# A change to a kernel

A Trainium2 kernel in Tile. Each change is traced through the code before it is run; then its result is given, and at the end why.

## The kernel

This version passes the check below. Parts that the changes do not touch are left out, as marked.

~~~python
from contextlib import ExitStack
import concourse.bass as bass
import concourse.tile as tile
from concourse import mybir
from concourse.bass import ts
from concourse.masks import make_identity
from concourse._compat import with_exitstack
F32 = mybir.dt.float32
AF = mybir.ActivationFunctionType
ALU = mybir.AluOpType
AX = mybir.AxisListType
PSUM = bass.MemoryType.PSUM
DRAM = bass.MemoryType.DRAM
P = 128
T = 512
NB = T // P
EPS = 1e-5
NORM_MIN = 1e-12
TOP_K = 6
BIG = 1610612736.0
I32 = mybir.dt.int32
PAD = -1.2345678e33
GONE = -3.0e38
def alive(gen):
    try:
        next(gen)
    except StopIteration:
        return False
    return True
def rounds(k):
    for _ in range(k):
        yield
def beside(gens, gap):
    gens, going, wait = list(gens), [], 0
    while gens or going:
        going = [g for g in going if alive(g)]
        if gens and wait <= 0:
            g = gens.pop(0)
            wait = gap
            if alive(g):
                going.append(g)
        wait -= 1
        if gens or going:
            yield
# ... lines 45 to 65 left out
):
    nc = tc.nc
    L, D = x.shape
    KD = D // P
    DI = w_dt_t.shape[0]
    M = DI // P
    G = M // 2
    NS = a_log.shape[1]
    TAPS = w_conv.shape[1]
    H = TAPS - 1
    SIZES = [T // 2] + [T] * (L // T - 1) + [T // 2]
    NC = len(SIZES)
    AT = [sum(SIZES[:c]) for c in range(NC)]
    E = router_t.shape[1]
    IS = sh_gate_t.shape[1]
    NSH = IS // P
    ID = D
    WT = D + 1
    RW = WT + E
    LANES = 3
    AHEAD = 2
    BANKS = 3
    SLOTS = (L - SIZES[-1]) * TOP_K // P + E - 1
    SLOTS += SLOTS % 2
    DUMMY = float(SLOTS * P)
    QC = -(-SLOTS // P)
    full = [max(0, (AT[c + 1] * TOP_K // P - (E - 1)) // 2 * 2) for c in range(NC - 1)]
    full[NC - 2] = SLOTS
    def blocks(c):
        return SIZES[c] // P
    const = ctx.enter_context(tc.tile_pool(name="const", bufs=1))
    stat = ctx.enter_context(tc.tile_pool(name="stat", bufs=1))
    q1 = ctx.enter_context(tc.tile_pool(name="q1", bufs=1))
    q2 = ctx.enter_context(tc.tile_pool(name="q2", bufs=2))
    dram = ctx.enter_context(tc.tile_pool(name="dram", bufs=2, space=DRAM))
    dr1 = ctx.enter_context(tc.tile_pool(name="dr1", bufs=1, space=DRAM))
    ps_m = ctx.enter_context(tc.tile_pool(name="ps_m", bufs=BANKS, space=PSUM))
    ctx.enter_context(tc.manual_schedule())
    held = [0]
    def room():
        while held[0] >= BANKS:
            yield
    def bank(name):
        held[0] += 1
        return ps_m.tile([P, T], F32, tag="mm", name=name)
    def free():
        held[0] -= 1
    threads = []
    def step():
        threads[:] = [g for g in threads if alive(g)]
    def drain(*gens):
        while any(g in threads for g in gens):
            step()
    ident = const.tile([P, P], F32, tag="ident", name="ident")
    make_identity(nc, ident)
    def normalize(rows, name):
        n = len(rows)
        mv = stat.tile([P, 16, 2], F32, tag="mv", name=f"mv_{name}", bufs=2)[:, :n]
        for b, row in enumerate(rows):
            st = stat.tile([P, 6], F32, tag="bn", name=f"bn_{name}_{b}", bufs=2)
            nc.vector.bn_stats(st, row)
            nc.vector.bn_aggr(mv[:, b, :], st)
        rstd = stat.tile([P, 16], F32, tag="rstd", name=f"rstd_{name}", bufs=2)[:, :n]
        nc.vector.tensor_scalar_add(rstd, mv[:, :, 1], EPS)
        yield
        nc.scalar.activation(rstd, rstd, AF.Sqrt)
        yield
        nc.vector.reciprocal(rstd, rstd)
        shift = stat.tile([P, 16], F32, tag="shift", name=f"shift_{name}", bufs=2)[:, :n]
        nc.vector.scalar_tensor_tensor(
            shift, mv[:, :, 0], -1.0, rstd, ALU.mult, ALU.mult
        )
        yield
        for b, row in enumerate(rows):
            nc.scalar.activation(
                row, row, AF.Identity, bias=shift[:, b : b + 1], scale=rstd[:, b : b + 1]
            )
    def load_expert_constants():
        nc.sync.dma_start(rw, router_t.rearrange("(k p) e -> p k e", p=P))
        nc.sync.dma_start(sbias, score_bias.partition_broadcast(P))
        nc.sync.dma_start(sg_w, sh_gate_t.rearrange("(k p) i -> p k i", p=P))
        nc.sync.dma_start(su_w, sh_up_t.rearrange("(k p) i -> p k i", p=P))
        nc.sync.dma_start(sd_w, sh_down_t.rearrange("(k p) d -> p k d", p=P))
        nc.vector.tensor_scalar_mul(sd_w, sd_w, 0.5)
    rw = const.tile([P, KD, E], F32, tag="rw", name="rw")
    sbias = const.tile([P, E], F32, tag="sbias", name="sbias")
    sg_w = const.tile([P, KD, IS], F32, tag="sg_w", name="sg_w")
    su_w = const.tile([P, KD, IS], F32, tag="su_w", name="su_w")
    sd_w = const.tile([P, NSH, D], F32, tag="sd_w", name="sd_w")
    ones = const.tile([P, P], F32, tag="ones", name="ones")
    nc.vector.memset(ones, 1.0)
    upto = const.tile([P, P], F32, tag="upto", name="upto")
# ... lines 158 to 161 left out
    rows_i = const.tile([P, L // P + 1], I32, tag="rows_i", name="rows_i")
    nc.gpsimd.iota(rows_i, pattern=[[P, L // P + 1]], base=0, channel_multiplier=1)
    place_i = const.tile([P, QC], I32, tag="place_i", name="place_i")
    nc.gpsimd.iota(place_i, pattern=[[P * P, QC]], base=0, channel_multiplier=P)
    place = const.tile([P, QC], F32, tag="place", name="place")
    nc.vector.tensor_copy(place, place_i)
    expert_i = const.tile([P, E], I32, tag="expert_i", name="expert_i")
    nc.gpsimd.iota(expert_i, pattern=[[1, E]], base=0, channel_multiplier=0)
    expert_no = const.tile([P, E], F32, tag="expert_no", name="expert_no")
    nc.vector.tensor_copy(expert_no, expert_i)
    rows_f = const.tile([P, L // P + 1], F32, tag="rows_f", name="rows_f")
    nc.vector.tensor_copy(rows_f, rows_i)
    blank = const.tile([P, RW], F32, tag="blank", name="blank")
    nc.vector.memset(blank, 0.0)
    nc.vector.tensor_copy(blank[:, ID : ID + 1], rows_f[:, L // P : L // P + 1])
    run = const.tile([P, E], F32, tag="run", name="run")
    given = const.tile([P, E], F32, tag="given", name="given")
    done = const.tile([P, E], F32, tag="done", name="done")
    opened = const.tile([P, E], F32, tag="opened", name="opened")
    total = const.tile([P, 2], F32, tag="total", name="total")
    lst = const.tile([P, 2, QC], F32, tag="lst", name="lst")
    for t in (run, given, done, opened, total, lst):
        nc.vector.memset(t, 0.0)
    xs = dr1.tile([(SLOTS + 1) * P, RW], F32, tag="xs", name="xs")
    acc = [dr1.tile([L + P, D], F32, tag=f"acc{i}", name=f"acc_{i}") for i in range(LANES)]
    def bound(c):
        return AT[c + 1] * TOP_K // P + E - 1 if c < NC - 2 else SLOTS + 1
    cleared_for = []
    def blanked(lo, hi, c):
        for j in range(lo, hi, 4):
            k = min(j + 4, hi)
            i = nc.sync.dma_start(
                xs[j * P : k * P, :].rearrange("(j p) f -> p j f", p=P),
                blank.unsqueeze(1).to_broadcast([P, k - j, RW]),
            )
            for v in puts + reads:
                tc.declare_no_dep(i.ins, v, reason="tiles not begun")
            cleared_for.append((c, i.ins))
            yield
    def cleared():
        for i in range(LANES):
            for lo in range(0 if i else L, L + P, T):
                hi = min(lo + T, L + P)
                nc.sync.dma_start(
                    acc[i][lo:hi, :].rearrange("(j p) f -> p j f", p=P),
                    blank[:, :D].unsqueeze(1).to_broadcast([P, (hi - lo) // P, D]),
                )
                yield
    row_of, x1T_of, hms_of, puts_of = {}, {}, {}, {}
    z_done, copied, turned_out = set(), set(), set()
    puts, reads, adds = [], [], []
    def prepare(c):
        nb, Tc = blocks(c), SIZES[c]
        row = row_of[c]
        x1T = q1.tile([P, KD, T], F32, tag="x1T", name=f"x1T_{c}")
        prob = stat.tile([P, NB, E], F32, tag="prob", name=f"prob_{c}")[:, :nb]
        mask = stat.tile([P, NB, E], F32, tag="mask", name=f"mask_{c}")[:, :nb]
        hms = []
        x1T_of[c], hms_of[c] = x1T, hms
        def turned(k):
            yield from room()
            pt = bank(f"pt_{c}_{k}")
            for b in range(nb):
                nc.tensor.transpose(pt[:, ts(b, P)], row[:, b, ts(k, P)], ident)
            yield
            nc.scalar.copy(x1T[:, k, :Tc], pt[:, :Tc])
            free()
        yield from beside([turned(k) for k in range(KD)], 1)
# ... lines 230 to 244 left out
        mx = stat.tile([P, NB], F32, tag="mx", name=f"mx_{c}")[:, :nb]
# ... lines 246 to 251 left out
        sm = stat.tile([P, NB], F32, tag="sm", name=f"sm_{c}")[:, :nb]
# ... lines 253 to 255 left out
        score = stat.tile([P, NB, E + 2], F32, tag="score", name=f"score_{c}")[:, :nb]
        left = stat.tile([P, NB, E + 2], F32, tag="left", name=f"left_{c}")[:, :nb]
        top = stat.tile([P, NB, 8], F32, tag="top", name=f"top_{c}")[:, :nb]
# ... lines 259 to 270 left out
        sm = stat.tile([P, NB], F32, tag="psm", name=f"psm_{c}")[:, :nb]
# ... lines 272 to 274 left out
        nc.vector.tensor_mul(
            row[:, :nb, WT:RW], prob, sm.unsqueeze(2).to_broadcast([P, nb, E])
        )
        if c < NC - 1:
            yield from ranked(c, mask)
        def shared(i):
            yield from room()
            pg = bank(f"spg_{c}_{i}")
            for k in range(KD):
                nc.tensor.matmul(
                    pg[:, :Tc], sg_w[:, k, ts(i, P)], x1T[:, k, :Tc],
                    start=(k == 0), stop=(k == KD - 1),
                )
            yield
            gt = q1.tile([P, T], F32, tag="sg", name=f"sg_{c}_{i}")[:, :Tc]
            nc.scalar.activation(gt, pg[:, :Tc], AF.Tanh, scale=0.5)
            yield
            hm = q2.tile([P, T], F32, tag="shm", name=f"shm_{c}_{i}")[:, :Tc]
            nc.vector.scalar_tensor_tensor(hm, gt, 1.0, pg[:, :Tc], ALU.add, ALU.mult)
            free()
            yield from room()
            pu = bank(f"spu_{c}_{i}")
            for k in range(KD):
                nc.tensor.matmul(
                    pu[:, :Tc], su_w[:, k, ts(i, P)], x1T[:, k, :Tc],
                    start=(k == 0), stop=(k == KD - 1),
                )
            yield
            yield
            nc.vector.tensor_mul(hm, hm, pu[:, :Tc])
            free()
            hms.append(hm)
        for i in range(NSH):
            yield from shared(i)
        if c == NC - 1:
            return
        for h in range(nb // 2):
            yield
            yield from room()
            po = bank(f"spo_{c}_{h}").rearrange("p (b d) -> p b d", d=D)
            for b in range(2):
# ... lines 316 to 322 left out
            base = q1.tile([P, 2, D], F32, tag="base", name=f"base_{c}_{h}")
# ... lines 324 to 332 left out
    def ranked(c, mask):
        nb = blocks(c)
        at = stat.tile([P, NB, 8], I32, tag="at", name=f"at_{c}")[:, :nb]
        def sm_tile(what, shape=None):
            return stat.tile(shape or [P, E], F32, tag=what, name=f"{what}_{c}")
        before = sm_tile("before", [P, NB, E])[:, :nb]
# ... lines 339 to 356 left out
        up, down = sm_tile("up"), sm_tile("down")
        half = (P - 1) / 2.0
        nc.vector.tensor_scalar(up, pc, half, BIG, ALU.add, ALU.add)
        nc.vector.tensor_scalar_add(up, up, -BIG)
        if c < NC - 2:
            nc.vector.tensor_scalar(down, pc, -half, BIG, ALU.add, ALU.add)
            nc.vector.tensor_scalar_add(down, down, -BIG)
        else:
            nc.vector.tensor_copy(down, up)
        new, end, start = sm_tile("new"), sm_tile("end"), sm_tile("start")
# ... lines 367 to 378 left out
        def wide(t):
            return t.unsqueeze(1).to_broadcast([P, nb, E])
# ... lines 381 to 392 left out
        part, fin = sm_tile("part"), sm_tile("fin")
# ... lines 394 to 400 left out
        base, first = sm_tile("base_e"), sm_tile("first")
# ... lines 402 to 419 left out
        def wide_q(t):
            return t.unsqueeze(1).to_broadcast([P, QC, E])
# ... lines 422 to 428 left out
        li = stat.tile([P, 2, QC], I32, tag="li", name=f"li_{c}")
# ... lines 430 to 442 left out
        order = dram.tile([2, QC * P], I32, tag="order", name=f"order_{c}")
# ... lines 444 to 446 left out
    def copies(c, at):
        row, n = row_of[c], 0
        for b in range(blocks(c)):
            for k in range(TOP_K):
# ... lines 451 to 454 left out
                i = nc.gpsimd.indirect_dma_start(
                    out=xs,
                    out_offset=bass.IndirectOffsetOnAxis(ap=at[:, b, k : k + 1], axis=0),
                    in_=row[:, b, :],
                    in_offset=None,
                )
# ... lines 461 to 471 left out
    def behind_puts(ins, c):
# ... lines 473 to 479 left out
        for name in puts_of[c]:
            tc.add_manual_dep(
# ... lines 482 to 485 left out
    def loaded(c, j, weights):
# ... lines 487 to 500 left out
        xt = q2.tile([P, 2, D + 1], F32, tag="xt", name=f"xt_{j}", bufs=3)
        wt = q2.tile([P, 2], F32, tag="wt", name=f"wt_{j}", bufs=8)
        gu, dn = [], []
        for i in range(2):
# ... lines 505 to 515 left out
            t = weights.tile([P, KD, 2 * P], F32, tag="gu", name=f"gu_{j + i}", bufs=6)
# ... lines 517 to 520 left out
            t = weights.tile([P, D], F32, tag="dn", name=f"dn_{j + i}", bufs=8)
            nc.sync.dma_start(t, down_t[bass.ds(e, 1), :, :].rearrange("o p d -> p (o d)"))
            dn.append(t)
        return xt, wt, gu, dn
    def turned_rows(j, xt):
        yield from room()
        pt = bank(f"pt_{j}")
        pt4 = pt.rearrange("p (i k t) -> p i k t", i=2, k=KD)
        for i in range(2):
            for k in range(KD):
                nc.tensor.transpose(pt4[:, i, k, :], xt[:, i, ts(k, P)], ident)
        yield
        xT = q2.tile([P, 2, KD, P], F32, tag="xsT", name=f"xsT_{j}")
        nc.scalar.copy(xT.rearrange("p i k t -> p (i k t)"), pt)
        free()
        no = q2.tile([P, 2], I32, tag="no", name=f"no_{j}", bufs=8)
        nc.scalar.copy(no, xt[:, :, D])
        turned_out.add(j)
        yield
        return xT, no
    def added(j, po, wt, no):
        yt = q2.tile([P, 2, D], F32, tag="yt", name=f"yt_{j}")
        for i in range(2):
            nc.scalar.mul(yt[:, i, :], po[:, i, :], wt[:, i : i + 1])
        free()
        yield
        for i in range(2):
            yield
            a = nc.gpsimd.indirect_dma_start(
                out=acc[(j + i) % LANES],
                out_offset=bass.IndirectOffsetOnAxis(ap=no[:, i : i + 1], axis=0),
                in_=yt[:, i, :],
                in_offset=None,
                compute_op=ALU.add,
            )
            adds.append(a.ins)
    def pair(j, xt, wt, gu, dn):
        xT, no = yield from turned_rows(j, xt)
        yield from room()
        pg = bank(f"pg_{j}").rearrange("p (h i t) -> p h i t", h=2, i=2)
        for h in range(2):
            for i in range(2):
                for k in range(KD):
                    nc.tensor.matmul(
                        pg[:, h, i, :], gu[i][:, k, ts(h, P)], xT[:, i, k, :],
                        start=(k == 0), stop=(k == KD - 1),
                    )
        yield
        gt = q2.tile([P, 2, P], F32, tag="gt", name=f"gt_{j}")
        nc.scalar.activation(gt, pg[:, 0, :, :], AF.Tanh, scale=0.5)
        yield
        hm = q2.tile([P, 2, P], F32, tag="hm", name=f"hm_{j}")
        nc.vector.scalar_tensor_tensor(gt, gt, 1.0, pg[:, 0, :, :], ALU.add, ALU.mult)
        nc.vector.tensor_mul(hm, gt, pg[:, 1, :, :])
        free()
        yield
        yield from room()
        po = bank(f"po_{j}").rearrange("p (i d) -> p i d", i=2)
        for i in range(2):
            nc.tensor.matmul(po[:, i, :], hm[:, i, :], dn[i], start=True, stop=True)
        yield
        yield from added(j, po, wt, no)
    def tiles(c, gap, js, weights, one):
        while c not in copied:
            yield
        if c == NC - 2:
            yield from rounds(4)
        st, going = {}, []
        for i in range(len(js) + AHEAD if js else 0):
            while i > 2 and i < len(js) and js[i - 3] not in turned_out:
                yield
            if i < len(js):
                st[i] = loaded(c, js[i], weights)
            k = i - AHEAD
            if 0 <= k < len(js):
                g = one(js[k], *st.pop(k))
                going.append(g)
                threads.append(g)
            yield from rounds(gap)
        while any(g in threads for g in going):
            yield
    def stage(c):
        return list(range(full[c - 1] if c else 0, full[c], 2))
    EARLY = 8
    with ExitStack() as c1:
        wp = c1.enter_context(tc.tile_pool(name="w1", bufs=1))
        p1 = c1.enter_context(tc.tile_pool(name="p1", bufs=1))
        p2 = c1.enter_context(tc.tile_pool(name="p2", bufs=2))
        p3 = c1.enter_context(tc.tile_pool(name="p3", bufs=3))
        qw = c1.enter_context(tc.tile_pool(name="qw", bufs=6))
        ps_y = c1.enter_context(tc.tile_pool(name="ps_y", bufs=1, space=PSUM))
        ps_a = c1.enter_context(tc.tile_pool(name="ps_a", bufs=3, space=PSUM))
        x_in = {}
        def load_x(c):
            t = p1.tile([P, NB, D], F32, tag="x", name=f"x_{c}")[:, : blocks(c)]
            nc.sync.dma_start(
                t, x[AT[c] : AT[c] + SIZES[c], :].rearrange("(b p) d -> p b d", p=P)
            )
            x_in[c] = t
        wcv = wp.tile([P, M, TAPS], F32, tag="wcv", name="wcv")
        nc.scalar.dma_start(wcv, w_conv.rearrange("(m p) k -> p m k", p=P))
        load_x(0)
        w_in = wp.tile([P, KD, 2 * DI], F32, tag="w_in", name="w_in")
        w_in_v = w_in_t.rearrange("(k p) o -> p k o", p=P)
        nc.sync.dma_start(w_in[:, :, :DI], w_in_v[:, :, :DI])
        bcv = wp.tile([P, M], F32, tag="bcv", name="bcv")
        bdt = wp.tile([P, M], F32, tag="bdt", name="bdt")
# ... lines 628 to 630 left out
        aneg = wp.tile([P, M, NS], F32, tag="aneg", name="aneg")
        nc.scalar.dma_start(aneg, a_log.rearrange("(m p) n -> p m n", p=P))
        w_bc = wp.tile([P, M, 2 * NS], F32, tag="w_bc", name="w_bc")
        nc.sync.dma_start(w_bc, w_bc_t.rearrange("(k p) o -> p k o", p=P))
        w_dt = wp.tile([P, M, DI], F32, tag="w_dt", name="w_dt")
        nc.sync.dma_start(w_dt, w_dt_t.rearrange("(k p) o -> p k o", p=P))
        nc.sync.dma_start(w_in[:, :, DI:], w_in_v[:, :, DI:])
        w_out = wp.tile([P, M, D], F32, tag="w_out", name="w_out")
        nc.sync.dma_start(w_out, w_out_t.rearrange("(k p) o -> p k o", p=P))
        taps = wp.tile([P, M, TAPS, P], F32, tag="taps", name="taps")
# ... lines 641 to 643 left out
        xin = wp.tile([P, M, H + T], F32, tag="xin", name="xin")
        nc.vector.memset(xin[:, :, :H], 0.0)
        hlast = wp.tile([P, NS, M], F32, tag="hlast", name="hlast")
# ... lines 647 to 650 left out
        def front(c, gap):
            nb, Tc = blocks(c), SIZES[c]
            xT = p2.tile([P, KD, T], F32, tag="xT", name=f"xT_{c}")
            xT_of[c] = xT
            def turned(k):
                yield from room()
                pt = bank(f"pxt_{c}_{k}")
                for b in range(nb):
                    nc.tensor.transpose(pt[:, ts(b, P)], x_in[c][:, b, ts(k, P)], ident)
                yield
                nc.scalar.copy(xT[:, k, :Tc], pt[:, :Tc])
                free()
# ... lines 663 to 669 left out
            u = p2.tile([P, M, T], F32, tag="u", name=f"u_{c}")[:, :, :Tc]
# ... lines 671 to 710 left out
            bc = p2.tile([2 * NS, T], F32, tag="bc", name=f"bc_{c}", bufs=1)[:, :Tc]
            nc.scalar.copy(bc, pb[: 2 * NS, :])
            free()
            dt = p2.tile([P, M, T], F32, tag="dt", name=f"dt_{c}")[:, :, :Tc]
            e = p1.tile([P, M, T], F32, tag="e", name=f"e_{c}")[:, :, :Tc]
            dt_of[c] = dt
            def stepped(m):
# ... lines 718 to 730 left out
                w = q1.tile([P, T], F32, tag="sg", name=f"w_{c}_{m}")[:, :Tc]
# ... lines 732 to 738 left out
            bcd = dram.tile([2 * NS, T], F32, tag="bcd", name=f"bcd_{c}")[:, :Tc]
# ... lines 740 to 749 left out
        def gate(c):
            while c - 1 not in z_done and c:
                yield
            z = p1.tile([P, NB, DI], F32, tag="z", name=f"z_{c}")[:, : blocks(c)]
            z_of[c] = z
            def projected(b):
                yield from room()
                pz = bank(f"pz_{c}_{b}")
                for k in range(KD):
                    nc.tensor.matmul(
                        pz, xT_of[c][:, k, ts(b, P)], w_in[:, k, DI:],
                        start=(k == 0), stop=(k == KD - 1),
                    )
                yield
                nc.scalar.copy(z[:, b, :], pz)
                free()
            yield from beside([projected(b) for b in range(blocks(c))], 2)
        def last_gate():
            yield from gate(NC - 1)
            yield
            nc.scalar.activation(z_of[NC - 1], z_of[NC - 1], AF.Silu)
            gated.add(NC - 1)
        def tail(c):
            nb = blocks(c)
            row = q1.tile([P, NB, RW], F32, tag="row", name=f"row_{c}")
            row_of[c] = row
            nc.sync.dma_start(
                row[:, :nb, :D],
                x[AT[c] : AT[c] + SIZES[c], :].rearrange("(b p) d -> p b d", p=P),
            )
            while (c, G - 1) not in multiplied:
                yield
            z = z_of[c]
            def turned(b, gts):
                yield from room()
                pg = bank(f"pgt_{c}_{b}")
                for k in range(M):
                    nc.tensor.transpose(pg[:, ts(k, P)], z[:, b, ts(k, P)], ident)
                yield
                gt = q2.tile([P, T], F32, tag="shm", name=f"gyt_{c}_{b}")
                nc.scalar.copy(gt, pg)
                free()
                gts[b] = gt
            for h in range(nb // 2):
                gts = {}
                yield from beside([turned(b, gts) for b in (2 * h, 2 * h + 1)], 1)
                yield
                yield from room()
                po = bank(f"px1_{c}_{h}").rearrange("p (b d) -> p b d", d=D)
                for b in range(2):
                    for k in range(M):
                        nc.tensor.matmul(
                            po[:, b, :], gts[2 * h + b][:, ts(k, P)], w_out[:, k, :],
                            start=(k == 0), stop=(k == M - 1),
                        )
                if h == nb // 2 - 1:
                    z_done.add(c)
                yield
                yield
                part = row[:, 2 * h : 2 * h + 2, :D]
                nc.vector.tensor_add(part, po, part)
                free()
            yield from normalize([row[:, b, :D] for b in range(nb)], f"a{c}")
            yield
            yield from prepare(c)
# ... lines 815 to 818 left out
        PER = G * NS * 2
        def load_bc(s, which):
            if s >= len(units) // 2:
                return
            c, g, n, _ = units[2 * s]
            t = p3.tile(
                [P, T], F32, tag="bc"[which] + "b", name=f"{'bc'[which]}b_{c}_{g}_{n}"
            )[:, : SIZES[c]]
            nc.sync.dma_start(
                t, bcd_of[c][2 * n + which : 2 * n + which + 1, :].partition_broadcast(P)
            )
            (c_of if which else b_of)[s] = t
        def du_at(q):
            if q >= len(units):
                return
            c, g, n, i = units[q]
            du = p3.tile([P, T], F32, tag="du", name=f"du_{q}", bufs=6)[:, : SIZES[c]]
            nc.gpsimd.tensor_mul(du, u_of[c][:, 2 * g + i, :], b_of[q // 2])
            du_of[q] = du
        def exp_at(q):
            if q >= len(units):
                return
            c, g, n, i = units[q]
            m = 2 * g + i
            h = ps_a.tile([P, T], F32, tag="h", name=f"h_{q}")[:, : SIZES[c]]
            nc.scalar.activation(
                h, dt_of[c][:, m, :], AF.Exp, scale=aneg[:, m, n : n + 1]
            )
            h_of[q] = h
        def keep(q):
            c, g, n, i = units[q]
            if c + 1 < NC:
                m = 2 * g + i
                nc.scalar.copy(hlast[:, n, m : m + 1], h_of[q][:, SIZES[c] - 1 : SIZES[c]])
        pending, multiplied = [], set()
        def summed(q):
            c, g, n, i = units[q]
            nb = blocks(c)
            if n == 0 and i == 0:
                y_of[c, g] = [
                    ps_y.tile([P, 2, DI // G], F32, tag=f"y{h}", name=f"y_{c}_{g}_{h}")
                    for h in range(nb // 2)
                ]
            hc = hc_of.pop(q)
            for b in range(nb):
                nc.tensor.matmul(
                    y_of[c, g][b // 2][:, b % 2, ts(i, P)], hc[:, ts(b, P)], ident,
                    start=(n == 0 and i == 0 and b % 2 == 0),
                    stop=(n == NS - 1 and i == 1 and b % 2 == 1),
                    is_transpose=True,
                )
        def multiply(c, g):
            assert c in gated
            for h, y in enumerate(y_of.pop((c, g))):
                part = z_of[c][:, 2 * h : 2 * h + 2, ts(g, DI // G)]
                nc.vector.tensor_mul(part, y, part)
            multiplied.add((c, g))
        pt = bank("warm")
        for _ in range(8):
# ... lines 878 to 880 left out
        first = front(0, 1)
        blanks = blanked(0, bound(0), 0)
        threads.append(first)
        while first in threads:
# ... lines 885 to 900 left out
        for q, (c, g, n, i) in enumerate(units):
            if q % PER == 0:
# ... lines 903 to 909 left out
                if c + 1 < NC:
                    mains.append(front(c + 1, 3))
                else:
                    mains.append(last_gate())
                if 0 < c < NC - 1:
                    ahead = blanked(bound(c - 1), bound(c), c)
                if 2 <= c:
                    late = tiles(c - 2, 4, stage(c - 2), qw, pair)
                    threads.append(late)
                if c == NC - 1:
                    early = tiles(NC - 2, 3, stage(NC - 2)[:EARLY], qw, pair)
                    threads.append(early)
                threads.extend(mains)
            if q % 4 == 0 and 0 < c < NC - 1:
                alive(ahead)
# ... lines 925 to 937 left out
            hc = p3.tile([P, T], F32, tag="hc", name=f"hc_{q}", bufs=6)[:, : SIZES[c]]
# ... lines 939 to 949 left out
            step()
            if q % PER == PER - 6:
                drain(*mains)
            if q % PER == PER - 1 and 0 < c < NC - 1:
                assert not alive(ahead)
        while pending:
            summed(pending.pop(0))
        step()
        multiply(NC - 1, G - 1)
        last_tail = tail(NC - 1)
        threads.append(last_tail)
        drain(last_tail, late, early)
    fw = ctx.enter_context(tc.tile_pool(name="fw", bufs=1))
    f2 = ctx.enter_context(tc.tile_pool(name="f2", bufs=2))
    f3 = ctx.enter_context(tc.tile_pool(name="f3", bufs=3))
    ps_o = ctx.enter_context(tc.tile_pool(name="ps_o", bufs=1, space=PSUM))
    ps_g = ctx.enter_context(tc.tile_pool(name="ps_g", bufs=3, space=PSUM))
    EG = 4
    last = NC - 1
    nb, Tc = blocks(last), SIZES[last]
    row, x1T, hms = row_of[last], x1T_of[last], hms_of[last]
    sums = [ps_o.tile([P, T], F32, tag=f"o{b}", name=f"o_{b}")[:, :D] for b in range(nb)]
    GU = KD * 2 * P
    wall = fw.tile([P, E, GU + D], F32, tag="wall", name="wall")
    def pair_of(j, xt, wt, es, _):
        xT, no = yield from turned_rows(j, xt)
        yield from room()
        pg = bank(f"pg_{j}").rearrange("p (i h t) -> p i h t", h=2, i=2)
        for i in range(2):
            for k in range(KD):
                w = wall[:, bass.ds(es[i], 1), ts(k, 2 * P)].rearrange("p o i -> p (o i)")
                nc.tensor.matmul(
                    pg[:, i].rearrange("p h t -> p (h t)"), xT[:, i, k, :], w,
                    start=(k == 0), stop=(k == KD - 1),
                )
        yield
        gt = f3.tile([P, 2, P], F32, tag="gtr", name=f"gt_{j}")
        nc.scalar.activation(gt, pg[:, :, 0, :], AF.Tanh, scale=0.5)
        yield
        nc.vector.scalar_tensor_tensor(gt, gt, 1.0, pg[:, :, 0, :], ALU.add, ALU.mult)
        nc.vector.tensor_mul(gt, gt, pg[:, :, 1, :])
        free()
        yield
        yield from room()
        pt = bank(f"pht_{j}")
        for i in range(2):
            nc.tensor.transpose(pt[:, ts(i, P)], gt[:, i, :], ident)
        yield
        hT = f3.tile([P, 2, P], F32, tag="hT", name=f"hT_{j}")
        nc.scalar.copy(hT.rearrange("p i t -> p (i t)"), pt[:, : 2 * P])
        free()
        yield
        yield from room()
        po = bank(f"po_{j}").rearrange("p (i d) -> p i d", i=2)
        for i in range(2):
            w = wall[:, bass.ds(es[i], 1), GU:].rearrange("p o i -> p (o i)")
            nc.tensor.matmul(po[:, i, :], hT[:, i, :], w, start=True, stop=True)
        yield
        yield from added(j, po, wt, no)
    columns, through = {}, []
    def weights():
        yield from room()
        pw = bank("pw")
        for b in range(nb):
            nc.tensor.transpose(pw[:E, ts(b, P)], row[:, b, WT:RW], ident)
        yield
        ct = f2.tile([E, T], F32, tag="ct", name="ct", bufs=1)[:, :Tc]
        nc.scalar.copy(ct, pw[:E, :Tc])
        free()
        yield
        cd = dram.tile([E, T], F32, tag="cd", name="cd", bufs=1)[:, :Tc]
        nc.sync.dma_start(cd, ct)
        yield
        for e in range(0, E, EG):
            while e >= 3 * EG and e - 2 * EG - 1 not in done_with:
                yield
            cb = f2.tile([P, EG, T // 2], F32, tag="cb", name=f"cb_{e}", bufs=3)
            nc.sync.dma_start(cb, cd[e : e + EG, :].partition_broadcast(P))
            for i in range(EG):
                columns[e + i] = cb[:, i, :]
            yield
    def second(hm, w, first, final):
        for b in range(nb):
            nc.tensor.matmul(sums[b], hm[:, ts(b, P)], w, start=first, stop=final)
    def expert(e):
        while e not in columns:
            yield
        yield from room()
        pg = ps_g.tile([P, T], F32, tag="g", name=f"pg_all_{e}")[:, :Tc]
        pu = bank(f"pu_all_{e}")[:, :Tc]
        for h, p in enumerate((pg, pu)):
            for k in range(KD):
                nc.tensor.matmul(
                    p, wall[:, e, (2 * k + h) * P : (2 * k + h + 1) * P], x1T[:, k, :Tc],
                    start=(k == 0), stop=(k == KD - 1),
                )
        yield
        g = f3.tile([P, Tc], F32, tag="g", name=f"g_all_{e}")
        nc.scalar.activation(g, pg, AF.Tanh, scale=0.5)
        yield
        nc.vector.scalar_tensor_tensor(g, g, 1.0, pg, ALU.add, ALU.mult)
        nc.vector.tensor_mul(g, g, columns[e])
        hm = f3.tile([P, Tc], F32, tag="hm", name=f"hm_all_{e}")
        nc.vector.tensor_mul(hm, g, pu)
        free()
        done_with.add(e)
        yield
        through.append(e)
        second(hm, wall[:, e, GU:], False, len(through) == E)
    def walls():
        for e in range(E):
            nc.sync.dma_start(
                wall[:, e, :GU].rearrange("p (k i) -> p k i", k=KD),
                gate_up_t[e].rearrange("(k p) i -> p k i", p=P),
            )
            nc.sync.dma_start(wall[:, e, GU:], down_t[e])
            if e % 2:
                yield
        stored.append(True)
    def dense():
        for i in range(NSH):
            second(hms[i], sd_w[:, i, :], i == 0, False)
        for e in range(E):
            g = expert(e)
            threads.append(g)
            yield from rounds(2)
            while HALF <= e + 1 and rest in threads:
                yield
        while g in threads:
            yield
        yield
        o = f2.tile([P, nb, D], F32, tag="last", name="out_last", bufs=1)
        for b in range(nb):
            nc.vector.tensor_add(o[:, b, :], sums[b], row[:, b, :D])
        yield from normalize([o[:, b, :] for b in range(nb)], f"f{last}")
        yield
        nc.sync.dma_start(
            out[AT[last] :, :].rearrange("(b p) d -> p b d", p=P), o
        )
    def finish(cs):
        while rest in threads:
            yield
        loads = []
        for c in cs:
            t = [
                f2.tile([P, NB, D], F32, tag=f"out{i}", name=f"out_{c}_{i}")
                for i in range(LANES)
            ]
            for i in range(LANES):
                nc.sync.dma_start(
                    t[i][:, : blocks(c)],
                    acc[i][AT[c] : AT[c] + SIZES[c], :].rearrange("(b p) d -> p b d", p=P),
                )
            loads.append(t)
            yield
        rows = []
        for c, t in zip(cs, loads):
            yield
            a = t[0][:, : blocks(c)]
            for b in t[1:]:
                nc.vector.tensor_add(a, a, b[:, : blocks(c)])
            rows += [a[:, b, :] for b in range(blocks(c))]
        yield from normalize(rows, f"f{cs[0]}")
        yield
        for c, t in zip(cs, loads):
            nc.sync.dma_start(
                out[AT[c] : AT[c] + SIZES[c], :].rearrange("(b p) d -> p b d", p=P),
                t[0][:, : blocks(c)],
            )
    def finishes():
        for lo in range(0, last, 2):
            yield from finish(list(range(lo, min(lo + 2, last))))
    def last_tiles():
        while not stored:
            yield
        yield from tiles(NC - 2, 3, stage(NC - 2)[EARLY:], None, pair_of)
    stored, done_with = [], set()
    HALF = 14
    rest = last_tiles()
    threads += [walls(), weights(), dense(), rest, finishes()]
    while threads:
        step()
def kernel(**inputs):
    import numpy as np
    import concourse.bacc as _bacc
    import concourse.tile as _tile
    from concourse import mybir as _mybir
    from concourse.bass_utils import run_bass_kernel_spmd as _run
    a = {k: np.asarray(v) for k, v in inputs.items()}
    x = a["L0_attn_x"]
    w_bc = np.stack([a["L0_attn_W_B"], a["L0_attn_W_C"]], axis=1)
    w_bc = w_bc.reshape(-1, w_bc.shape[-1])
    ins = {
        "x": x.reshape(-1, x.shape[-1]),
        "w_in_t": a["L0_attn_W_in"].T,
        "w_conv": a["L0_attn_W_conv"][:, 0, :],
        "b_conv": a["L0_attn_b_conv"],
        "w_dt_t": a["L0_attn_W_dt"].T,
        "b_dt": a["L0_attn_b_dt"],
        "w_bc_t": w_bc.T,
        "a_log": a["L0_attn_A_log"],
        "w_out_t": a["L0_attn_W_out"].T,
        "router_t": a["L0_ffn_router_weight"].T,
        "score_bias": a["L0_ffn_e_score_bias"],
        "gate_up_t": a["L0_ffn_gate_up_proj"].transpose(0, 2, 1),
        "down_t": a["L0_ffn_down_proj"].transpose(0, 2, 1),
        "sh_gate_t": a["L0_ffn_shared_gate_w"].T,
        "sh_up_t": a["L0_ffn_shared_up_w"].T,
        "sh_down_t": a["L0_ffn_shared_down_w"].T,
    }
    nc = _bacc.Bacc("TRN2", target_bir_lowering=False, num_devices=1)
    arrays, args = {}, []
    for name, v in ins.items():
        v = np.ascontiguousarray(v)
        arrays[f"in_{name}_dram"] = v
        args.append(
            nc.dram_tensor(
                f"in_{name}_dram", v.shape, _mybir.dt.from_np(v.dtype), kind="ExternalInput"
            ).ap()
        )
    shape = ins["x"].shape
    args.append(
        nc.dram_tensor(
            "out_0_dram", shape, _mybir.dt.from_np(np.dtype("float32")), kind="ExternalOutput"
        ).ap()
    )
    with _tile.TileContext(nc) as tc:
        kernel_body(tc, *args)
    r = _run(nc, [arrays], core_ids=[0])
    return r.results[0]["out_0_dram"].reshape(x.shape)
~~~

## The check

Each version is built for the chip and then run in the instruction-level simulator with its race detector on. The run must end, and the outputs must be finite and agree with the reference within bounds. A version can fail by a data race, a semaphore race, a deadlock, NaN or inf, wrong values, a read of memory that it has not written, or a refusal by the build. The simulator fills memory that was never written with NaN and refuses most reads of bytes that still belong to an earlier tile. Tile gives a tile its slot at its first write; tiles of one tag take their slots in the order in which the code first writes them, while other ready work may be reordered; a deadlock over slots is found when the kernel is built.

## Change 1, to the kernel above

~~~diff
--- before.py
+++ after.py
@@ -75,22 +75,23 @@
     H = TAPS - 1
     SIZES = [T // 2] + [T] * (L // T - 1) + [T // 2]
     NC = len(SIZES)
-    AT = [sum(SIZES[:c]) for c in range(NC)]
+    AT = [sum(SIZES[:c]) for c in range(NC + 1)]
     E = router_t.shape[1]
     IS = sh_gate_t.shape[1]
     NSH = IS // P
     ID = D
     WT = D + 1
     RW = WT + E
-    LANES = 3
+    LANES = 4
     AHEAD = 2
     BANKS = 3
-    SLOTS = (L - SIZES[-1]) * TOP_K // P + E - 1
+    MORE = 5
+    SLOTS = L * TOP_K // P + E - 1
     SLOTS += SLOTS % 2
     DUMMY = float(SLOTS * P)
     QC = -(-SLOTS // P)
-    full = [max(0, (AT[c + 1] * TOP_K // P - (E - 1)) // 2 * 2) for c in range(NC - 1)]
-    full[NC - 2] = SLOTS
+    full = [max(0, (AT[c + 1] * TOP_K // P - (E - 1)) // 2 * 2) for c in range(NC)]
+    full[NC - 1] = SLOTS
     def blocks(c):
         return SIZES[c] // P
     const = ctx.enter_context(tc.tile_pool(name="const", bufs=1))
@@ -101,15 +102,24 @@
     dr1 = ctx.enter_context(tc.tile_pool(name="dr1", bufs=1, space=DRAM))
     ps_m = ctx.enter_context(tc.tile_pool(name="ps_m", bufs=BANKS, space=PSUM))
     ctx.enter_context(tc.manual_schedule())
-    held = [0]
+    held, turn = [0], [0]
+    pools = [ps_m] * BANKS
     def room():
-        while held[0] >= BANKS:
+        while held[0] >= len(pools):
             yield
     def bank(name):
         held[0] += 1
-        return ps_m.tile([P, T], F32, tag="mm", name=name)
+        turn[0] += 1
+        return pools[turn[0] % len(pools)].tile([P, T], F32, tag="mm", name=name)
     def free():
         held[0] -= 1
+    live = {}
+    def take(tag, n):
+        while live.get(tag, 0) >= n:
+            yield
+        live[tag] = live.get(tag, 0) + 1
+    def give(tag):
+        live[tag] -= 1
     threads = []
     def step():
         threads[:] = [g for g in threads if alive(g)]
@@ -182,10 +192,11 @@
     lst = const.tile([P, 2, QC], F32, tag="lst", name="lst")
     for t in (run, given, done, opened, total, lst):
         nc.vector.memset(t, 0.0)
+    between = const.tile([P, 1], F32, tag="between", name="between")
     xs = dr1.tile([(SLOTS + 1) * P, RW], F32, tag="xs", name="xs")
     acc = [dr1.tile([L + P, D], F32, tag=f"acc{i}", name=f"acc_{i}") for i in range(LANES)]
     def bound(c):
-        return AT[c + 1] * TOP_K // P + E - 1 if c < NC - 2 else SLOTS + 1
+        return AT[c + 1] * TOP_K // P + E - 1 if c < NC - 1 else SLOTS + 1
     cleared_for = []
     def blanked(lo, hi, c):
         for j in range(lo, hi, 4):
@@ -275,8 +286,7 @@
         nc.vector.tensor_mul(
             row[:, :nb, WT:RW], prob, sm.unsqueeze(2).to_broadcast([P, nb, E])
         )
-        if c < NC - 1:
-            yield from ranked(c, mask)
+        yield from ranked(c, mask)
         def shared(i):
             yield from room()
             pg = bank(f"spg_{c}_{i}")
@@ -306,8 +316,6 @@
             hms.append(hm)
         for i in range(NSH):
             yield from shared(i)
-        if c == NC - 1:
-            return
         for h in range(nb // 2):
             yield
             yield from room()
@@ -358,7 +366,7 @@
         half = (P - 1) / 2.0
         nc.vector.tensor_scalar(up, pc, half, BIG, ALU.add, ALU.add)
         nc.vector.tensor_scalar_add(up, up, -BIG)
-        if c < NC - 2:
+        if c < NC - 1:
             nc.vector.tensor_scalar(down, pc, -half, BIG, ALU.add, ALU.add)
             nc.vector.tensor_scalar_add(down, down, -BIG)
         else:
@@ -452,6 +460,8 @@
                 n += 1
                 if n % 3 == 0:
                     yield
+                if c == NC - 1:
+                    nc.gpsimd.memset(between, 0.0)
                 i = nc.gpsimd.indirect_dma_start(
                     out=xs,
                     out_offset=bass.IndirectOffsetOnAxis(ap=at[:, b, k : k + 1], axis=0),
@@ -523,6 +533,7 @@
             dn.append(t)
         return xt, wt, gu, dn
     def turned_rows(j, xt):
+        yield from take("xsT", 2)
         yield from room()
         pt = bank(f"pt_{j}")
         pt4 = pt.rearrange("p (i k t) -> p i k t", i=2, k=KD)
@@ -538,7 +549,8 @@
         turned_out.add(j)
         yield
         return xT, no
-    def added(j, po, wt, no):
+    def added(j, po, wt, no, lane):
+        yield from take("yt", 2)
         yt = q2.tile([P, 2, D], F32, tag="yt", name=f"yt_{j}")
         for i in range(2):
             nc.scalar.mul(yt[:, i, :], po[:, i, :], wt[:, i : i + 1])
@@ -547,13 +559,14 @@
         for i in range(2):
             yield
             a = nc.gpsimd.indirect_dma_start(
-                out=acc[(j + i) % LANES],
+                out=acc[lane + (j + i) % 2],
                 out_offset=bass.IndirectOffsetOnAxis(ap=no[:, i : i + 1], axis=0),
                 in_=yt[:, i, :],
                 in_offset=None,
                 compute_op=ALU.add,
             )
             adds.append(a.ins)
+        give("yt")
     def pair(j, xt, wt, gu, dn):
         xT, no = yield from turned_rows(j, xt)
         yield from room()
@@ -565,6 +578,8 @@
                         pg[:, h, i, :], gu[i][:, k, ts(h, P)], xT[:, i, k, :],
                         start=(k == 0), stop=(k == KD - 1),
                     )
+        give("xsT")
+        yield from take("hm", 2)
         yield
         gt = q2.tile([P, 2, P], F32, tag="gt", name=f"gt_{j}")
         nc.scalar.activation(gt, pg[:, 0, :, :], AF.Tanh, scale=0.5)
@@ -578,15 +593,19 @@
         po = bank(f"po_{j}").rearrange("p (i d) -> p i d", i=2)
         for i in range(2):
             nc.tensor.matmul(po[:, i, :], hm[:, i, :], dn[i], start=True, stop=True)
-        yield
-        yield from added(j, po, wt, no)
+        give("hm")
+        give("dn")
+        yield
+        yield from added(j, po, wt, no, 0)
     def tiles(c, gap, js, weights, one):
         while c not in copied:
             yield
-        if c == NC - 2:
+        if c >= NC - 2:
             yield from rounds(4)
         st, going = {}, []
         for i in range(len(js) + AHEAD if js else 0):
+            if i < len(js) and weights is not None:
+                yield from take("dn", 4)
             while i > 2 and i < len(js) and js[i - 3] not in turned_out:
                 yield
             if i < len(js):
@@ -601,13 +620,12 @@
             yield
     def stage(c):
         return list(range(full[c - 1] if c else 0, full[c], 2))
-    EARLY = 8
+    qw = ctx.enter_context(tc.tile_pool(name="qw", bufs=6))
     with ExitStack() as c1:
         wp = c1.enter_context(tc.tile_pool(name="w1", bufs=1))
         p1 = c1.enter_context(tc.tile_pool(name="p1", bufs=1))
         p2 = c1.enter_context(tc.tile_pool(name="p2", bufs=2))
         p3 = c1.enter_context(tc.tile_pool(name="p3", bufs=3))
-        qw = c1.enter_context(tc.tile_pool(name="qw", bufs=6))
         ps_y = c1.enter_context(tc.tile_pool(name="ps_y", bufs=1, space=PSUM))
         ps_a = c1.enter_context(tc.tile_pool(name="ps_a", bufs=3, space=PSUM))
         x_in = {}
@@ -917,7 +935,7 @@
                     late = tiles(c - 2, 4, stage(c - 2), qw, pair)
                     threads.append(late)
                 if c == NC - 1:
-                    early = tiles(NC - 2, 3, stage(NC - 2)[:EARLY], qw, pair)
+                    early = tiles(NC - 2, 3, stage(NC - 2), qw, pair)
                     threads.append(early)
                 threads.extend(mains)
             if q % 4 == 0 and 0 < c < NC - 1:
@@ -958,19 +976,14 @@
         multiply(NC - 1, G - 1)
         last_tail = tail(NC - 1)
         threads.append(last_tail)
-        drain(last_tail, late, early)
+        while NC - 1 not in z_done or late in threads:
+            step()
     fw = ctx.enter_context(tc.tile_pool(name="fw", bufs=1))
-    f2 = ctx.enter_context(tc.tile_pool(name="f2", bufs=2))
     f3 = ctx.enter_context(tc.tile_pool(name="f3", bufs=3))
-    ps_o = ctx.enter_context(tc.tile_pool(name="ps_o", bufs=1, space=PSUM))
-    ps_g = ctx.enter_context(tc.tile_pool(name="ps_g", bufs=3, space=PSUM))
-    EG = 4
-    last = NC - 1
-    nb, Tc = blocks(last), SIZES[last]
-    row, x1T, hms = row_of[last], x1T_of[last], hms_of[last]
-    sums = [ps_o.tile([P, T], F32, tag=f"o{b}", name=f"o_{b}")[:, :D] for b in range(nb)]
+    pools += [ctx.enter_context(tc.tile_pool(name="ps_n", bufs=MORE, space=PSUM))] * MORE
     GU = KD * 2 * P
     wall = fw.tile([P, E, GU + D], F32, tag="wall", name="wall")
+    sums = fw.tile([P, L // P, D], F32, tag="sums", name="sums")
     def pair_of(j, xt, wt, es, _):
         xT, no = yield from turned_rows(j, xt)
         yield from room()
@@ -982,6 +995,7 @@
                     pg[:, i].rearrange("p h t -> p (h t)"), xT[:, i, k, :], w,
                     start=(k == 0), stop=(k == KD - 1),
                 )
+        give("xsT")
         yield
         gt = f3.tile([P, 2, P], F32, tag="gtr", name=f"gt_{j}")
         nc.scalar.activation(gt, pg[:, :, 0, :], AF.Tanh, scale=0.5)
@@ -1005,57 +1019,7 @@
             w = wall[:, bass.ds(es[i], 1), GU:].rearrange("p o i -> p (o i)")
             nc.tensor.matmul(po[:, i, :], hT[:, i, :], w, start=True, stop=True)
         yield
-        yield from added(j, po, wt, no)
-    columns, through = {}, []
-    def weights():
-        yield from room()
-        pw = bank("pw")
-        for b in range(nb):
-            nc.tensor.transpose(pw[:E, ts(b, P)], row[:, b, WT:RW], ident)
-        yield
-        ct = f2.tile([E, T], F32, tag="ct", name="ct", bufs=1)[:, :Tc]
-        nc.scalar.copy(ct, pw[:E, :Tc])
-        free()
-        yield
-        cd = dram.tile([E, T], F32, tag="cd", name="cd", bufs=1)[:, :Tc]
-        nc.sync.dma_start(cd, ct)
-        yield
-        for e in range(0, E, EG):
-            while e >= 3 * EG and e - 2 * EG - 1 not in done_with:
-                yield
-            cb = f2.tile([P, EG, T // 2], F32, tag="cb", name=f"cb_{e}", bufs=3)
-            nc.sync.dma_start(cb, cd[e : e + EG, :].partition_broadcast(P))
-            for i in range(EG):
-                columns[e + i] = cb[:, i, :]
-            yield
-    def second(hm, w, first, final):
-        for b in range(nb):
-            nc.tensor.matmul(sums[b], hm[:, ts(b, P)], w, start=first, stop=final)
-    def expert(e):
-        while e not in columns:
-            yield
-        yield from room()
-        pg = ps_g.tile([P, T], F32, tag="g", name=f"pg_all_{e}")[:, :Tc]
-        pu = bank(f"pu_all_{e}")[:, :Tc]
-        for h, p in enumerate((pg, pu)):
-            for k in range(KD):
-                nc.tensor.matmul(
-                    p, wall[:, e, (2 * k + h) * P : (2 * k + h + 1) * P], x1T[:, k, :Tc],
-                    start=(k == 0), stop=(k == KD - 1),
-                )
-        yield
-        g = f3.tile([P, Tc], F32, tag="g", name=f"g_all_{e}")
-        nc.scalar.activation(g, pg, AF.Tanh, scale=0.5)
-        yield
-        nc.vector.scalar_tensor_tensor(g, g, 1.0, pg, ALU.add, ALU.mult)
-        nc.vector.tensor_mul(g, g, columns[e])
-        hm = f3.tile([P, Tc], F32, tag="hm", name=f"hm_all_{e}")
-        nc.vector.tensor_mul(hm, g, pu)
-        free()
-        done_with.add(e)
-        yield
-        through.append(e)
-        second(hm, wall[:, e, GU:], False, len(through) == E)
+        yield from added(j, po, wt, no, 2)
     def walls():
         for e in range(E):
             nc.sync.dma_start(
@@ -1066,67 +1030,41 @@
             if e % 2:
                 yield
         stored.append(True)
-    def dense():
-        for i in range(NSH):
-            second(hms[i], sd_w[:, i, :], i == 0, False)
-        for e in range(E):
-            g = expert(e)
-            threads.append(g)
-            yield from rounds(2)
-            while HALF <= e + 1 and rest in threads:
-                yield
-        while g in threads:
-            yield
-        yield
-        o = f2.tile([P, nb, D], F32, tag="last", name="out_last", bufs=1)
-        for b in range(nb):
-            nc.vector.tensor_add(o[:, b, :], sums[b], row[:, b, :D])
-        yield from normalize([o[:, b, :] for b in range(nb)], f"f{last}")
-        yield
-        nc.sync.dma_start(
-            out[AT[last] :, :].rearrange("(b p) d -> p b d", p=P), o
-        )
-    def finish(cs):
-        while rest in threads:
-            yield
-        loads = []
-        for c in cs:
-            t = [
-                f2.tile([P, NB, D], F32, tag=f"out{i}", name=f"out_{c}_{i}")
-                for i in range(LANES)
-            ]
-            for i in range(LANES):
-                nc.sync.dma_start(
-                    t[i][:, : blocks(c)],
-                    acc[i][AT[c] : AT[c] + SIZES[c], :].rearrange("(b p) d -> p b d", p=P),
-                )
-            loads.append(t)
-            yield
-        rows = []
-        for c, t in zip(cs, loads):
-            yield
-            a = t[0][:, : blocks(c)]
-            for b in t[1:]:
-                nc.vector.tensor_add(a, a, b[:, : blocks(c)])
-            rows += [a[:, b, :] for b in range(blocks(c))]
-        yield from normalize(rows, f"f{cs[0]}")
-        yield
-        for c, t in zip(cs, loads):
-            nc.sync.dma_start(
-                out[AT[c] : AT[c] + SIZES[c], :].rearrange("(b p) d -> p b d", p=P),
-                t[0][:, : blocks(c)],
-            )
+    FEW, MANY = 2, 4
+    def rows_of(t, b, n):
+        return t[b * P : (b + n) * P, :].rearrange("(b p) d -> p b d", p=P)
+    def halfway():
+        while early in threads or last_tail in threads:
+            yield
+        for b in range(0, L // P, FEW):
+            other = qw.tile([P, FEW, D], F32, tag="gu", name=f"other_{b}")
+            nc.sync.dma_start(sums[:, b : b + FEW, :], rows_of(acc[0], b, FEW))
+            nc.sync.dma_start(other, rows_of(acc[1], b, FEW))
+            yield from rounds(6)
+            nc.vector.tensor_add(sums[:, b : b + FEW, :], sums[:, b : b + FEW, :], other)
+    def finish(b):
+        part = wall[:, b : b + MANY, :].rearrange("p e i -> p (e i)")
+        part = part[:, : 2 * MANY * D].rearrange("p (l b d) -> p l b d", l=2, d=D)
+        for i in range(2):
+            nc.sync.dma_start(part[:, i], rows_of(acc[2 + i], b, MANY))
+        yield
+        whole = sums[:, b : b + MANY, :]
+        for i in range(2):
+            nc.vector.tensor_add(whole, whole, part[:, i])
+        yield from normalize([sums[:, b + i, :] for i in range(MANY)], f"f{b}")
+        yield
+        nc.sync.dma_start(rows_of(out, b, MANY), whole)
     def finishes():
-        for lo in range(0, last, 2):
-            yield from finish(list(range(lo, min(lo + 2, last))))
+        while rest in threads or half in threads:
+            yield
+        yield from beside([finish(b) for b in range(0, L // P, MANY)], 1)
     def last_tiles():
         while not stored:
             yield
-        yield from tiles(NC - 2, 3, stage(NC - 2)[EARLY:], None, pair_of)
-    stored, done_with = [], set()
-    HALF = 14
-    rest = last_tiles()
-    threads += [walls(), weights(), dense(), rest, finishes()]
+        yield from tiles(NC - 1, 3, stage(NC - 1), None, pair_of)
+    stored = []
+    rest, half = last_tiles(), halfway()
+    threads += [walls(), rest, half, finishes()]
     while threads:
         step()
 def kernel(**inputs):
~~~

### Trace

1. The diff, in order.
- Constants: `AT` gets NC+1 entries, `LANES` goes from 3 to 4, `SLOTS` counts all L rows, and `full` gets NC entries with `full[NC-1] = SLOTS`.
- Banks: `bank` rotates over `pools`, and `take`/`give` count emitted holders of a tag.
- `between` [P,1] is new, and `bound` switches at `NC - 1`.
- `prepare` runs `ranked` and the `base` part for the last chunk too. `ranked` closes with `down = up` at c = NC-1. `copies` memsets `between` for the last chunk.
- `turned_rows`, `added`, `pair` and `tiles` get counters on xsT, yt, hm and dn, and `added` gets a lane.
- `qw` moves out of `c1`. `early` takes the whole of stage(NC-2). The drain before `c1` closes is shortened.
- The second half drops the dense path and its pools. `ps_n` adds 5 banks, `sums` and `halfway` are new, and `finish` lands data in `wall`.

2. Numbers. `pt4` needs 2·KD·128 = 512, so KD = 2 and D = 256. L and E are not printed. L = 2048 and E = 16 serve as an illustration: SIZES 256, 512, 512, 512, 256, NC = 5, AT = 0, 256, 768, 1280, 1792, 2048. SLOTS = 96 + 15 = 111, made even: 112. `full` = 0, 20, 44, 68, 112, so stage(3) is 44..66 and stage(4) is 68..110. `AT[c + 1]` for c = 4 reads AT[5], which now exists.

3. Closing `c1` early. Does a live thread still use a closed pool? The loop runs `while NC - 1 not in z_done or late in threads`. `z_done.add(c)` follows the emission of the last `w_out` matmuls, whose `gts` come from `q2`. What `tail` prints after that uses `row` (q1), `po` (ps_m) and stat tiles. `early` uses `qw`, now outside, and q2. The printed accesses to w1, p1 and p2 tiles are all emitted before the exit. `prepare` is partly left out; its printed tiles come from q1, q2, stat and the `pools` of `bank`. Closed as far as printed.

4. PSUM total. `ps_y` holds tags y0 and y1 (2 banks) and `ps_a` 3, so their closing gives 5. `MORE = 5` beside BANKS = 3 makes 8 banks, the number the Trainium skill's PSUM page gives per partition. Closed.

5. Can the new counters stop the generators? In `pair`, a holder of hm waits for room while others hold pg and wait for hm. `take("dn", 4)` permits four pairs before their `po`: two hold hm, so at most two hold pg, and the third bank goes to shorter holders. A pair holding `po` in `take("yt", 2)` waits only on scatters that ask for no bank. It moves.

6. Bank rotation. `held < 8` does not prove that the particular pool picked has an emitted release: three old ps_m banks may be held when the turn returns to ps_m. PE then waits for a release emitted later. In `pair_of` those releases are ACT or DVE work on matmuls already emitted, so their matmuls do not stand behind the blocked PE instruction. A remaining `early` pair can hold pg until an hm is given, and hm is given after a later PE matmul. This needs a long hold and an unlucky turn, so it stays possible and unproved.

7. Lanes. `early` adds to acc[0] and acc[1], the last stage to acc[2] and acc[3]. `cleared` runs over `range(LANES)`, so lane 3 is zeroed; rows 0..L of lane 0 are left to `base`, which now also runs for the last chunk. `halfway` waits for `early` and `last_tail` before it emits loads of lanes 0 and 1. `other` has gu's size, [P,2,256]. Closed.

8. `finish`. `part` needs 2·4·256 = 2048 elements of 4·768 = 3072. It starts after `rest` and `half` have left `threads`, and Tile orders the overwrite of `wall` after its matmul reads. With b = 12 it takes `wall[:, 12:16]`, in range for E = 16; a smaller E would not do, and E is not printed. The staggered `normalize` calls use two rstd slots: the third call's write waits for ACT work whose inputs precede it on DVE, so no cycle forms.

9. `nc.gpsimd.memset(between, 0.0)` writes an SBUF tile that no printed line reads. It is legal on that engine.

10. Now `bound`. Who blanks xs rows? `xs` has (SLOTS+1)·P rows, 113 tiles in the illustration. The printed writers of blanks are `blanked(0, bound(0), 0)` and, under `if 0 < c < NC - 1`, `blanked(bound(c - 1), bound(c), c)`. By hand: c = 0 covers 0..12+15 = 27; c = 1 covers 27..51; c = 2 covers 51..75; c = 3 covers 75..bound(3). Before the change bound(NC-2) was SLOTS+1, so c = 3 finished the job. Now `if c < NC - 1` gives bound(3) = 84 + 15 = 99.

11. The `else SLOTS + 1` branch answers only for c = NC-1, and the printed guard never calls `blanked` for that c. Tiles 99..112 stay unblanked, the dummy tile 112 included. For any L and E the gap is at least 256·6/128 + 1 = 13 tiles.

12. Could `copies` fill all those rows? It scatters L·TOP_K = 12288 rows, 96 tiles' worth, while 112 tiles are processed. Each expert ends with a partly filled tile, and slots beyond the last opened one get no row at all. The tail of the numbering is where the spare places fall, so on ordinary routing tiles 99..111 contain rows that no put names.

13. Are those rows read? `stage(NC - 1)` runs to `full[NC - 1] = SLOTS`, so `last_tiles` calls `loaded` for j = 98, 100, ..., 110. Most of `loaded` is left out, but its result `xt` [P,2,D+1] carries the row index in column D, the column `blank` seeds with `rows_f[:, L // P]`. Then `turned_rows` transposes xt and does `nc.scalar.copy(no, xt[:, :, D])`, and `added` scatters by `no`. An unblanked row gives never-written data, and even its destination index is undefined.

14. Could an unseen line blank the rest? The left-out lines are unchanged, and in the earlier version nothing remained beyond bound(NC-2). No printed line does it.

15. Weighing: the bank rotation is a possible stop. The missing blanks hold on every schedule, as the slot counts are fixed at build. The forecast is a failure in the last stage's loads of xs, by reading rows never written; NaN in xt and a bad scatter index would be the consequence.

Verdict before the run: it reads memory that it has not written, or goes out of bounds (chance of passing: 6 in 100).

### Result

The version produced NaN or inf.

~~~text
NonfiniteError: xs_118 has 32896 nan elements, 100%
~~~

## Trying a fix

Steps 10 to 13 found this fault: 32896 is 128·257, one `xt` load of P rows by D + 1, wholly unwritten, from `xs`. Extending the three `0 < c < NC - 1` guards lets chunk NC-1 blank `bound(NC - 2)` to `SLOTS + 1`, as the new `bound` expects.

~~~diff
--- before.py
+++ after.py
@@ -930,5 +930,5 @@
                 else:
                     mains.append(last_gate())
-                if 0 < c < NC - 1:
+                if 0 < c:
                     ahead = blanked(bound(c - 1), bound(c), c)
                 if 2 <= c:
@@ -939,5 +939,5 @@
                     threads.append(early)
                 threads.extend(mains)
-            if q % 4 == 0 and 0 < c < NC - 1:
+            if q % 4 == 0 and 0 < c:
                 alive(ahead)
             if i == 0:
@@ -969,5 +969,5 @@
             if q % PER == PER - 6:
                 drain(*mains)
-            if q % PER == PER - 1 and 0 < c < NC - 1:
+            if q % PER == PER - 1 and 0 < c:
                 assert not alive(ahead)
         while pending:
~~~

With L = 2048 and E = 16 the last chunk blanks tiles 99 to 112 in four DMAs, fewer than the six of a middle chunk, so the closing assertion should hold. The blanks precede the last `tail`, whose puts likely wait on `cleared_for` by chunk number. The ranges meet without overlap. What remains is a second fault behind the NaN, in the left-out dependency lines or the new lanes; it weighs moderately. Chance of passing: 76 in 100.

The patched version passed the check.

The run bears out the missing blanks. The patch cures the fault: the blanks of the last range are emitted before the last `tail` is started, and the change keeps its stages and lanes. The forecast's "a second fault behind the NaN" did not show in this check. That the puts "likely wait on `cleared_for` by chunk number" is a guess at left-out lines. Nothing is given up beyond the added blanking DMAs; the patched version was not run on a chip.

## Why change 1 failed

The rule comes from the check: the simulator fills memory that was never written with NaN, so every row of `xs` that a stage may load needs a blank or a put first. Before the change the guard was sufficient, because `bound(NC-2)` was `SLOTS + 1` and the last chunk was not ranked.

A chip would likely be harmed too (not run): `nc.scalar.copy(no, xt[:, :, D])` turns leftover bytes into scatter indices and leftover values feed the adds. The Trainium skill's hang page names a write to an invalid address as a cause of DMA aborts.

The trace in hindsight. Steps 10, 11 and 13 decided it and hold; their bounds are recounted correctly for the illustrative L and E. Step 12's "Each expert ends with a partly filled tile" and its claim about the tail of the numbering are guesses resting on the left-out part of `ranked`; the message's 100% fits a slot that received no row. Step 13 inferred the load from left-out lines of `loaded`, and the column count supports it. Step 6's bank-rotation doubt did not stop the build, since the simulator reached `xs`; the patched version keeps the same `pools` lines and passed.

To carry over. When a change moves the bounds of a staged scatter, check that the guards calling the clearing generator move with the bound function, by summing the cleared ranges against every slot later read that the puts may leave unwritten.
